# A change to a kernel

A Trainium2 kernel in raw Bass. Each change is traced through the code before it is run; then its result is given, and at the end why.

## The inputs

The reference program's inputs, by name, type and shape:

~~~text
x: float32 [4096, 128]
adj: float32 [4096, 4096]
L0_gnn_t: float32 []
L0_gnn_alpha: float32 []
L0_gnn_beta: float32 []
L1_gnn_kernel: float32 [128, 128]
L1_gnn_bias: float32 [128]
L1_gnn_beta: float32 [4096]
L2_gnn_W: float32 [128, 128]
L2_gnn_b: float32 [128]
L3_gnn_embed: float32 [128, 128]
L3_gnn_layer: float32 [256, 128]
L3_gnn_embed_bias: float32 [128]
L3_gnn_layer_bias: float32 [128]
~~~

## The kernel

This version passes the check below. Parts that the changes do not touch are left out, as marked.

~~~python
from contextlib import ExitStack
import concourse.bass as bass
from concourse import mybir
F32, F16 = mybir.dt.float32, mybir.dt.float16
U8, U16, F8 = mybir.dt.uint8, mybir.dt.uint16, mybir.dt.float8e4
ALU, ACT = mybir.AluOpType, mybir.ActivationFunctionType
N, D = 4096, 128
P = 128
NB = N // P
NP = NB // 2
BC = 4
NCH = NB // BC
CW = BC * P
HALF = N // 2
HPC = 2 * BC
TPH = HALF // 2 // P
NG = 4
GB = NB // NG
RING = 4
Z_AHEAD = 1
EARLY = 2
CAST_AT = [3 * m + r for m in range(HPC) for r in (1, 2)]
TURN_AT = [3 * m + 2 for m in range(HPC)]
PLACE_AT = [3 * m + 8 for m in range(HPC)]
HD_AT = [8 + 3 * m for m in range(NCH)]
H_SCALE = 4096.0
U_SCALE = 16384.0
A_BYTE = 64.0
A_VALUE = 2.0
E_SHIFT = 10.0
LN_EPS, COS_EPS, EPS = 1e-5, 1e-8, 1e-7
MAX_TANH = 1.0 - 1e-6
QUARTERS = ([(0, q) for q in range(7)] + [(1, q) for q in range(7)] + [(0, 7), (1, 7)]
            + [(c, q) for c in range(2, NCH) for q in range(8)])
QUARTERS_3 = ([(c, q) for q4 in ((0, 1, 2, 3), (4, 5), (6, 7)) for c in (0, 1, 2) for q in q4]
              + [(c, q) for c in range(3, NCH) for q in range(8)])
W_01 = [15, 21, 27, 33, 40, 48, 56, 64]
W_AFTER = (W_01, W_01, [15, 21, 29, 36, 47, 52, 63, 68], [19, 21, 28, 34, 41, 49, 57, 64])
T_AFTER = ([w + 5 for w in W_01], (), [20, 26, 37, 43, 54, 59, 70, 75], ())
V_AFTER = tuple([t + 1 for t in ts] for ts in T_AFTER)
def program(nc, x_in, adj, alpha, beta, l1_kernel, l1_bias, l1_beta, l2_w, l2_b, embed, layer,
            embed_bias, layer_bias, out):
    ctx = ExitStack()
    with ctx:
        def sb(name, shape, dt=F32):
            return ctx.enter_context(nc.sbuf_tensor(name, shape, dt))
        def sem(name):
            return ctx.enter_context(nc.semaphore(name))
        ds = bass.ds
        adj_t = sb("adj_t", [P, NP, N], U16)
        adj_u8 = adj_t[:, :, :].bitcast(U8).rearrange("p c (i t) -> p c i t", t=2)
        adj_f8 = adj_t[:, :, :].bitcast(F8).rearrange("p c (i t) -> p c i t", t=2)
        x = sb("x", [P, NB, D])
        LO, HI = 0, 1
        h_a = sb("h_a", [P, NB, 2, D + 2], F16)
        stage = sb("stage", [P, 2, HALF])
        h_c = stage[:, :, :].rearrange("p a n -> p (a n)").bitcast(F16).rearrange(
            "p (k r f) -> p k r f", r=2, f=D)
        u_t = sb("u_t", [P, 2, N], F16)
        hw = u_t[:, :, :].rearrange("p a n -> p (a n)").bitcast(F32).rearrange(
            "p (k f) -> p k f", f=D)
        bytes8 = sb("bytes8", [P, 2, HALF], U8)
        hd_f = bytes8[:, :, :].bitcast(F32)
        ez = sb("ez", [P, RING, CW])
        e_parts = sb("e_parts", [P, 2, RING, CW], F16)
        agg_sb = ez[:, 0, :]
        hf = ez[:, 1, :].rearrange("p (b f) -> p b f", f=D)
        g_f = ez[:, 2:4, :].rearrange("p a (b f) -> p (a b) f", f=D)
        ep = e_parts[:, :, :, :].rearrange("p a r n -> p (a r n)")
        hs = ep[:, 0:2 * CW].rearrange("p (b r f) -> p b r f", r=2, f=D)
        v0 = ep[:, 2 * CW:6 * CW].bitcast(F32).rearrange("p (b f) -> p b f", f=D)
        act_junk = ep[:, 6 * CW:8 * CW].bitcast(F32).rearrange("p (b f) -> p b f", f=D)
        tmp = bytes8[:, 0, :].bitcast(F32).rearrange("p (b f) -> p b f", f=D)
        ht_sb = bytes8[:, 1, :].bitcast(F32)
        h0f = adj_t[:, :, (NCH - 1) * CW:].bitcast(F32).rearrange("p c (t f) -> p c t f", t=2)
        u0f = adj_t[:, :, 5 * CW:6 * CW].bitcast(F32).rearrange("p c (t f) -> p c t f", t=2)
        u0p = adj_t[:, :, 6 * CW:7 * CW].bitcast(F16).rearrange("p c (t r f) -> p c t r f", r=2, t=2)
        kernel_sb = sb("kernel_sb", [D, D])
        w_sb = sb("w_sb", [D, D])
        embed_top = sb("embed_top", [D, 2, D])
        bot_ident = sb("bot_ident", [D, 2, D])
        ident32 = bot_ident[:, 1, :]
        ident16 = sb("ident16", [P, P], F16)
        ident16x2 = sb("ident16x2", [P, P], F16)
        bias_bc = sb("bias_bc", [P, 4, D])
        l1_bias_bc, l2_b_bc, eb_bc, lb_bc = (bias_bc[:, n, :] for n in range(4))
        scal = sb("scal", [P, 12])
        (alpha_c, beta_c, e_alpha, sig_c, sig_h, x_coef, beta_s, shift_c, y2_embed, y2_layer,
         neg_half, half) = (scal[:, n:n + 1] for n in range(12))
        deg_parts = sb("deg_parts", [P, NB, 4])
        cols = sb("cols", [P, 11, NB])
        (deg, dis, inv_deg, inv_beta, d2, l1b, rs0, nb0, sq_h, norm0, run0) = (
            cols[:, n, :] for n in range(11))
        st = sb("st", [P, GB, 6])
        mv = sb("mv", [P, BC, 2])
        mv0 = sb("mv0", [P, NB, 2])
        small = sb("small", [P, 4, BC])
        rec, ve, rs, nb = (small[:, n, :] for n in range(4))
        PB = 2 * BC
        hyp = sb("hyp", [P, 26, PB])
        (n_h, l_h, v_sq, n_v, v_y, a_c, b_c, at_n, at_o, at_t, at_u, at_l, at_w, th_q, th,
         th_a, th_x, x2, a_sq, n_a, n_h2, cat_sq, n_cat, tq, h2_sq, r_a) = (
            hyp[:, n, :] for n in range(26))
        ps_s = ctx.enter_context(nc.psum_tensor("ps_s", [P, 4, CW], F32))
        ps_acc = ctx.enter_context(nc.psum_tensor("ps_acc", [P, 2, CW], F32))
        ps_t = ctx.enter_context(nc.psum_tensor("ps_t", [P, 2, CW], F32))
        ps_t16 = ps_t[:, :, :].bitcast(F16)
        ps_s16 = ps_s[:, :, :].bitcast(F16)
        att_acc = ps_acc[:, :, :].rearrange("p k (b f) -> p (k b) f", b=2)
        w_out = ps_s[:, 0, :].rearrange("p (b f) -> p b f", f=D)
        w_out2 = ps_s[:, :, :].rearrange("p a (b r f) -> p (a b) r f", b=2, r=2)
        prep_out = ps_s[:, 2, :].rearrange("p (b f) -> p b f", f=D)
        prep_out2 = ps_s[:, 2:4, :].rearrange("p a (b r f) -> p (a b) r f", b=2, r=2)
        names = ("params_in stored cast_done turned adj_placed ident_ok sig_e col_ok "
                 "stats_ok rstd_ok scale_ok relu_ok hi_ok sq_ok norm_ok split0_ok u_hi_ok u_ok ut_ps ut_ok "
                 "s_done z_done exp_done ehi_done elo_done e_used acc_free "
                 "pow_in pow_ok hd_sum hd_hi hd_ok agg_done agg_out w_done l_stats l_rstd l_scale "
                 "l_relu l_split ht_ps ht_out prep_done bias_in hw_out x_done h_sq_in n_h_ok v_sq_in n_v_ok "
                 "h2_sq_in n_h2_ok a_sq_in n_a_ok cat_sq_in n_cat_ok "
                 "tanh_in tanh_out ln_in ln_out h2_ok v_ok v_out "
                 "split_g").split()
        S = {n: sem(n) for n in names}
        adj_in = [sem("adj_in0"), sem("adj_in1")]
        x_loaded = [sem(f"x_loaded{n}") for n in range(NG)]
        (params_in, stored, cast_done, turned, adj_placed, ident_ok, sig_e, col_ok,
         stats_ok, rstd_ok, scale_ok, relu_ok, hi_ok, sq_ok, norm_ok, split0_ok, u_hi_ok, u_ok, ut_ps, ut_ok,
         s_done, z_done, exp_done, ehi_done, elo_done, e_used, acc_free,
         pow_in, pow_ok, hd_sum, hd_hi, hd_ok, agg_done, agg_out, w_done, l_stats, l_rstd, l_scale,
         l_relu, l_split, ht_ps, ht_out, prep_done, bias_in, hw_out, x_done, h_sq_in, n_h_ok, v_sq_in, n_v_ok,
         h2_sq_in, n_h2_ok, a_sq_in, n_a_ok, cat_sq_in, n_cat_ok,
         tanh_in, tanh_out, ln_in, ln_out, h2_ok, v_ok, v_out,
         split_g) = (S[n] for n in names)
        adj_rows = adj.rearrange("(c p t) n -> p c t n", p=P, t=2)
        x_view = x_in.rearrange("(c p t) f -> p c t f", p=P, t=2)
        out_view = out.rearrange("(c p t) f -> p c t f", p=P, t=2)
        N_PARAMS = 12
        def parts_of(buf):
            return h_c if buf else h_a[:, :, :, 0:D]
        def hd_of(m):
            return hd_f[:, m % 2, :].rearrange("p (b f) -> p b f", f=D)
        def pairs(ap):
            return ap.rearrange("p (c t) f -> p c t f", t=2)
        block = ctx.enter_context(nc.Block())
        @block.sync
        def _(sp):
# ... lines 146 to 153 left out
            with sp.Fori(0, NCH) as i:
                for m in range(HPC):
                    hh, b = m // BC, m % BC
                    sp.wait_ge(cast_done, HPC * i + m + 1)
                    sp.dma_start(stage[:, m % 2, :],
                                 adj_rows[:, ds(2 * i + b // 2, 1), b % 2, hh * HALF:(hh + 1) * HALF]
                                 .rearrange("p a n -> p (a n)")).then_inc(adj_in[m % 2], 16)
            with sp.Fori(0, NCH) as m:
                sp.wait_ge(x_done, m + 1)
                sp.dma_start(out_view[:, ds(2 * m, 2), :, :], pairs(x[:, ds(BC * m, BC), :])
                             ).then_inc(stored, 16)
            sp.wait_ge(stored, 16 * NCH)
        @block.gpsimd
        def _(pool):
# ... lines 168 to 180 left out
            def power(col, e):
                return g.tensor_tensor(col, col, e.broadcast_to(col.shape), ALU.pow)
            for n in range(NG):
                pool.wait_ge(stats_ok, n + 1)
                power(rs0[:, GB * n:GB * (n + 1)], neg_half).then_inc(rstd_ok, 1)
            def quarter(buf, q):
                return buf[:, 2 * q:2 * q + 2]
            def low_u(q):
                pool.wait_ge(u_hi_ok, q + 1)
                g.tensor_tensor(quarter(u0p, q)[:, :, :, LO, :], quarter(u0f, q),
                                quarter(u0p, q)[:, :, :, HI, :], ALU.subtract).then_inc(u_ok, 1)
            for n in range(NG):
                cols_n = slice(GB * n, GB * (n + 1))
                pool.wait_ge(sq_ok, n + 1)
                g.tensor_tensor(norm0[:, cols_n], sq_h[:, cols_n], half.broadcast_to([P, GB]),
                                ALU.pow).then_inc(norm_ok, 1)
                if n:
# ... lines 198 to 207 left out
            def low_part(s, base):
                pool.wait_ge(ehi_done, base + s + 1)
                g.tensor_tensor(e_parts[:, LO, s % RING, :], ez[:, s % RING, :],
                                e_parts[:, HI, s % RING, :], ALU.subtract).then_inc(elo_done, 1)
            def root_degree(i):
                pool.wait_ge(pow_in, i + 1)
                power(dis[:, ds(BC * i, BC)], neg_half).then_inc(pow_ok, 1)
            with pool.Fori(0, NCH - 1) as i:
                for s in range(NB):
# ... lines 217 to 225 left out
            def rstd(at):
                pool.wait_ge(l_stats, at + 1)
                power(ve, neg_half).then_inc(l_rstd, 1)
            def root(src, dst, ready, done, count):
                pool.wait_ge(ready, count)
                g.tensor_tensor(dst, src, half.broadcast_to(dst.shape), ALU.pow).then_inc(done, 1)
            def of_chunk(cols, par):
                return cols[:, BC * par:BC * (par + 1)]
            with pool.Fori(0, NCH) as m:
                rstd(m)
                pool.wait_ge(l_relu, m + 1)
                g.tensor_tensor(x[:, ds(BC * m, BC), :], x[:, ds(BC * m, BC), :],
                                l1_bias_bc.unsqueeze(1).broadcast_to([P, BC, D]), ALU.add
                                ).then_inc(bias_in, 1)
            with pool.Fori(0, NCH) as m:
                rstd(NCH + m)
            def root_h(m, par):
                root(sq_h[:, ds(BC * m, BC)], of_chunk(n_h, par), h_sq_in, n_h_ok, m + 1)
            def root_v(at, par):
                root(of_chunk(v_sq, par), of_chunk(n_v, par), v_sq_in, n_v_ok, at + 1)
            def roots_of_pair(i):
                for par in (0, 1):
                    root_v(2 * i + par, par)
                for par in (0, 1):
                    root(of_chunk(h2_sq, par), of_chunk(n_h2, par), h2_sq_in, n_h2_ok,
                         2 * i + par + 1)
# ... lines 252 to 268 left out
        def _(act):
            a = nc.scalar
            one = lambda v: v.rearrange("(a n) -> a n", a=1).broadcast_to([P, v.shape[0]])
            for dst, src in ((alpha_c, one(alpha)), (beta_c, one(beta)),
                             (kernel_sb[:, :], l1_kernel), (w_sb[:, :], l2_w),
# ... lines 274 to 280 left out
            def cast_quarter(i, m, r):
                hh, b = m // BC, m % BC
                if r == 0:
                    act.wait_ge(adj_in[m % 2], (HPC // 2 * i + m // 2 + 1) * 16)
                    act.wait_ge(turned, HPC * i + m + 1)
                cut = slice(HALF // 2 * r, HALF // 2 * (r + 1))
                last = a.activation(bytes8[:, m % 2, cut], stage[:, m % 2, cut], ACT.Copy,
                                    scale=A_BYTE,
                                    accum_out=deg_parts[:, ds(BC * i + b, 1), 2 * hh + r])
                if r:
                    last.then_inc(cast_done, 1)
            def cast_half(i, m):
                for r in range(2):
                    cast_quarter(i, m, r)
            def relu_group(n):
                act.wait_ge(scale_ok, n + 1)
                for k in range(GB * n, GB * (n + 1)):
                    last = a.activation(h0f[:, k // 2, k % 2, :], x[:, k, :], ACT.Relu,
                                        bias=nb0[:, k:k + 1], scale=rs0[:, k:k + 1])
                    if k % BC == BC - 1:
                        last.then_inc(relu_ok, 1)
            def put_ut(q):
                act.wait_ge(ut_ps, q + 1)
                a.activation(u_t[:, :, CW * q:CW * (q + 1)],
                             ps_s16[:, q % 4, :].rearrange("p (r i) -> p r i", r=2), ACT.Copy
                             ).then_inc(ut_ok, 1)
# ... lines 307 to 322 left out
            put_ut(7)
            def exp_step(s, base):
                act.wait_ge(z_done, base + s + 1)
                act.wait_ge(elo_done, base + s + 1)
                a.activation(ez[:, s % RING, :], ps_s[:, s % RING, :], ACT.Exp, scale=beta_s,
                             bias=shift_c).then_inc(exp_done, 1)
            act.wait_ge(col_ok, 1)
            with act.Fori(0, NCH - 1) as i:
                for s in range(NB):
                    exp_step(s, NB * i)
                    if s in CAST_AT:
                        m = CAST_AT.index(s)
                        cast_quarter(i + 1, m // 2, m % 2)
            for s in range(NB):
                exp_step(s, NB * (NCH - 1))
                if s in HD_AT:
                    m = HD_AT.index(s)
                    if m == 0:
                        act.wait_ge(pow_ok, NCH)
                    act.wait_ge(hd_sum, m + 1)
                    hd = hd_of(m)
                    for b in range(BC):
                        a.activation(hd[:, b, :], hd[:, b, :], ACT.Copy,
                                     scale=dis[:, BC * m + b:BC * m + b + 1])
                    act.drain()
                    a.activation(h_c[:, BC * m:BC * (m + 1), HI, :], hd, ACT.Copy
                                 ).then_inc(hd_hi, 1)
            def agg_evac(at, par, bank=None):
                act.wait_ge(agg_done, at + 1)
                act.wait_ge(w_done, at + 1)
                a.activation(agg_sb, ps_acc[:, par, :] if bank is None else bank, ACT.Copy,
                             scale=1.0 / (H_SCALE * A_VALUE)).then_inc(agg_out, 1)
            def relu_chunk(m, at):
                act.wait_ge(l_scale, at + 1)
                act.wait_ge(l_split, at + 1)
                for b in range(BC):
                    last = a.activation(hf[:, b, :], x[:, ds(BC * m + b, 1), :]
                                        .rearrange("p a f -> p (a f)"), ACT.Relu,
                                        bias=nb[:, b:b + 1], scale=rs[:, b:b + 1])
                last.then_inc(l_relu, 1)
            def ht_evac(at):
                act.wait_ge(ht_ps, at + 1)
                a.activation(ht_sb, ps_t[:, 0, :], ACT.Copy, scale=1.0 / H_SCALE
                             ).then_inc(ht_out, 1)
            with act.Fori(0, NCH // 2) as i:
                for par in range(2):
                    agg_evac(2 * i + par, par)
                    relu_chunk(2 * i + par, 2 * i + par)
                    ht_evac(2 * i + par)
            with act.Fori(0, NCH // 2) as i:
                for par in range(2):
                    agg_evac(NCH + 2 * i + par, par)
                    relu_chunk(2 * i + par, NCH + 2 * i + par)
            def squares(src, dst, scale=1.0, ready=None, count=0):
                act.drain()
                if ready is not None:
                    act.wait_ge(ready, count)
                for b in range(BC):
                    last = a.activation(act_junk[:, b, :], src(b), ACT.Square, scale=scale,
                                        accum_out=dst(b))
                return last
            def squares_h(m):
                squares(lambda b: hf[:, b, :], lambda b: sq_h[:, ds(BC * m + b, 1)],
                        scale=1.0 / H_SCALE).then_inc(h_sq_in, 1)
            def prep_evac(m, par):
                act.wait_ge(prep_done, NCH + m + 1)
                a.activation(v0[:, BC * par:BC * (par + 1), :], prep_out2[:, :, 0, :], ACT.Copy
                             ).then_inc(v_out, 1)
                squares(lambda b: prep_out2[:, b, 0, :],
                        lambda b: v_sq[:, BC * par + b:BC * par + b + 1]).then_inc(v_sq_in, 1)
                a.activation(hw[:, ds(BC * m, BC), :], prep_out2[:, :, 1, :], ACT.Copy
                             ).then_inc(hw_out, 1)
            def ln_step(k):
                act.wait_ge(ln_in, k)
                a.activation(at_l, at_u, ACT.Ln).then_inc(ln_out, 1)
            def tanh_step(k, src):
                act.wait_ge(tanh_in, k)
                a.activation(th, src, ACT.Tanh).then_inc(tanh_out, 1)
            def squares_h2(i):
                for par in range(2):
                    squares(lambda b: g_f[:, BC * par + b, :],
                            lambda b: h2_sq[:, BC * par + b:BC * par + b + 1],
                            ready=h2_ok, count=2 * i + par + 1
                            ).then_inc(h2_sq_in, 1)
            agg_evac(2 * NCH, 0)
            relu_chunk(0, 2 * NCH)
            squares_h(0)
            agg_evac(2 * NCH + 1, 1)
            ht_evac(NCH)
            relu_chunk(1, 2 * NCH + 1)
            prep_evac(0, 0)
            squares_h(1)
            with act.Fori(0, NCH // 2 - 1) as i:
                m = 2 * i + 2
                ht_evac(NCH + m - 1)
                prep_evac(m - 1, 1)
                ln_step(2 * i + 1)
                tanh_step(i + 1, n_v)
                agg_evac(2 * NCH + m, 0)
                squares_h2(i)
                ln_step(2 * i + 2)
                agg_evac(2 * NCH + m + 1, 1)
                relu_chunk(m, 2 * NCH + m)
                squares_h(m)
                ht_evac(NCH + m)
                relu_chunk(m + 1, 2 * NCH + m + 1)
                prep_evac(m, 0)
                squares_h(m + 1)
            i = NCH // 2 - 1
            ht_evac(2 * NCH - 1)
            prep_evac(NCH - 1, 1)
            ln_step(2 * i + 1)
            tanh_step(i + 1, n_v)
            squares_h2(i)
            ln_step(2 * i + 2)
            def layer3_pair(i, even_bank):
                for par in range(2):
                    agg_evac(3 * NCH + 2 * i + par, par, even_bank if par == 0 else None)
                    squares(lambda b: w_out2[:, BC * par + b, 1, :],
                            lambda b: a_sq[:, BC * par + b:BC * par + b + 1],
                            ready=w_done, count=3 * NCH + 2 * i + par + 2
                            ).then_inc(a_sq_in, 1)
                tanh_step(NCH // 2 + 2 * i + 1, n_a)
                for par in range(2):
                    squares(lambda b: v0[:, BC * par + b, :],
                            lambda b: v_sq[:, BC * par + b:BC * par + b + 1],
                            ready=v_ok, count=2 * i + par + 1
                            ).then_inc(v_sq_in, 1)
                ln_step(NCH + i + 1)
                tanh_step(NCH // 2 + 2 * i + 2, n_v)
            with act.Fori(0, NCH // 4) as j:
                layer3_pair(2 * j, ps_acc[:, 0, :])
                layer3_pair(2 * j + 1, ps_t[:, 1, :])
        @block.vector
        def _(dve):
            v = nc.vector
            def scale0(n):
                g = slice(GB * n, GB * (n + 1))
                dve.wait_ge(rstd_ok, n + 1)
                v.tensor_scalar(rs0[:, g], rs0[:, g], H_SCALE, None, ALU.mult)
                dve.drain()
                v.scalar_tensor_tensor(nb0[:, g], mv0[:, g, 0], -1.0, rs0[:, g], ALU.mult,
                                       ALU.mult).then_inc(scale_ok, 1)
            for n in range(NG):
                dve.wait_ge(x_loaded[n], 16)
                for k in range(GB):
                    v.bn_stats(st[:, k, :], x[:, GB * n + k, :])
                dve.drain()
                for k in range(GB):
                    v.bn_aggr(mv0[:, GB * n + k, :], st[:, k, :])
                dve.drain()
                v.tensor_scalar(rs0[:, GB * n:GB * (n + 1)], mv0[:, GB * n:GB * (n + 1), 1],
                                LN_EPS, None, ALU.add).then_inc(stats_ok, 1)
                if n:
                    scale0(n - 1)
            scale0(NG - 1)
            def high_h(n):
                for q in (2 * n, 2 * n + 1):
                    dve.wait_ge(relu_ok, q + 1)
                    dst = h_a[:, BC * q:BC * (q + 1), :, 0:D].rearrange(
                        "p (c t) r f -> p c t r f", t=2)
                    v.tensor_copy(dst[:, :, :, HI, :], h0f[:, 2 * q:2 * q + 2]
                                  ).then_inc(hi_ok, 1)
                    for b in range(BC):
                        k = BC * q + b
                        h = h0f[:, k // 2, k % 2, :]
                        last = v.scalar_tensor_tensor(g_f[:, k % GB, :], h,
                                                      1.0 / (H_SCALE * H_SCALE), h, ALU.mult,
                                                      ALU.mult, accum_out=sq_h[:, k:k + 1])
                last.then_inc(sq_ok, 1)
                dve.drain()
            run_pairs = run0.rearrange("p (c t) -> p c t", t=2)
            def high_u(n):
                g = slice(GB * n, GB * (n + 1))
                dve.wait_ge(norm_ok, n + 1)
                v.tensor_scalar(run0[:, g], norm0[:, g], COS_EPS, None, ALU.max)
                dve.drain()
                v.reciprocal(run0[:, g], run0[:, g])
                dve.drain()
                v.tensor_scalar(run0[:, g], run0[:, g], U_SCALE / H_SCALE, None, ALU.mult)
                dve.drain()
                quarters = [slice(2 * q, 2 * q + 2) for q in (2 * n, 2 * n + 1)]
                for cs in quarters:
                    v.tensor_tensor(u0f[:, cs], h0f[:, cs], run_pairs[:, cs, :].unsqueeze(3)
                                    .broadcast_to([P, 2, 2, D]), ALU.mult)
                dve.drain()
                for cs in quarters:
                    v.tensor_copy(u0p[:, cs, :, HI, :], u0f[:, cs]).then_inc(u_hi_ok, 1)
            def place(m, col, n):
                hh = m // BC
                dve.wait_ge(turned, n + 3)
                v.tensor_copy(adj_t[:, TPH * hh:TPH * (hh + 1), col],
                              ps_t16[:, m % 2, :].bitcast(U16).rearrange("p (c i) -> p c i", i=P)
                              ).then_inc(adj_placed, 1)
            def place_first(m):
                place(m, slice(P * (m % BC), P * (m % BC + 1)), m)
            def x_minus_h(c, blocks):
                v.scalar_tensor_tensor(pairs(x[:, blocks, :]), h0f[:, c, :, :], x_coef,
                                       pairs(x[:, blocks, :]), ALU.mult, ALU.add)
                dve.drain()
            high_h(0)
            for n in range(1, NG):
# ... lines 525 to 540 left out
            for n, (y, y2) in enumerate(((eb_bc, y2_embed), (lb_bc, y2_layer))):
                v.scalar_tensor_tensor(g_f[:, n, :], y, 1.0, y, ALU.mult, ALU.mult, accum_out=y2)
            dve.drain()
            for m in range(4, HPC):
                place_first(m)
            def z_step(s, base, col, chunk):
                if s % NB == 0:
                    dve.wait_ge(adj_placed, HPC * (chunk + 1) + 2)
                dve.wait_ge(s_done, base + s + 1)
                k = s % NB
                v.tensor_tensor(ps_s[:, s % RING, :], ps_s[:, s % RING, :],
                                adj_u8[:, k // 2, col, k % 2], ALU.mult).then_inc(z_done, 1)
            def high_part(s, base):
                dve.wait_ge(exp_done, base + s + RING + 1)
                dve.wait_ge(e_used, base + s + 1)
                v.tensor_copy(e_parts[:, HI, s % RING, :], ez[:, s % RING, :]
                              ).then_inc(ehi_done, 1)
            def att_tail(i):
                dve.wait_ge(e_used, NB * (i + 1) + RING)
                v.reciprocal(rec, att_acc[:, :, D])
                dve.drain()
                v.tensor_scalar(rec, rec, sig_h, None, ALU.mult)
                dve.drain()
                for b in range(BC):
                    xb = x[:, ds(BC * i + b, 1), :].rearrange("p a f -> p (a f)")
                    last = v.scalar_tensor_tensor(xb, att_acc[:, b, 0:D], rec[:, b:b + 1], xb,
                                                  ALU.mult, ALU.add)
                    if b % 2:
                        last.then_inc(acc_free, 1)
            def degrees(i):
                cut = ds(BC * i, BC)
                dve.wait_ge(adj_placed, HPC * (i + 1) + 2)
                v.tensor_reduce(deg[:, cut], deg_parts[:, cut, :], mybir.AxisListType.X,
                                ALU.add)
                dve.drain()
                v.tensor_scalar(deg[:, cut], deg[:, cut], 1.0 / A_BYTE, None, ALU.mult)
                dve.drain()
                v.tensor_scalar(dis[:, cut], deg[:, cut], 1.0, None, ALU.max
                                ).then_inc(pow_in, 1)
            def hd_low(m):
                dve.wait_ge(hd_hi, m + 1)
                dst = h_c[:, BC * m:BC * (m + 1), :, :]
                v.tensor_tensor(dst[:, :, LO, :], hd_of(m), dst[:, :, HI, :], ALU.subtract
                                ).then_inc(hd_ok, 1)
            for s in range(Z_AHEAD):
                z_step(s, 0, slice(0, CW), 0)
            for s in range(EARLY):
                z_step(s + Z_AHEAD, 0, slice(0, CW), 0)
                high_part(s, 0)
            x_minus_h(slice(NP - 2, NP), slice(NB - BC, NB))
            with dve.Fori(0, NCH - 1) as i:
                for s in range(EARLY, NB + EARLY):
                    if s in PLACE_AT:
                        m = PLACE_AT.index(s)
                        place(m, ds(CW * (i + 1) + P * (m % BC), P), HPC * (i + 1) + m)
                    z_s = s + Z_AHEAD
                    z_step(z_s, NB * i, ds(CW * (i + z_s // NB), CW), i + z_s // NB)
                    high_part(s, NB * i)
                    if s == 16:
                        degrees(i)
                    if s == EARLY + 2:
                        x_minus_h(ds(2 * i, 2), ds(BC * i, BC))
                att_tail(i)
            for s in range(EARLY, NB):
                if s + Z_AHEAD < NB:
                    z_step(s + Z_AHEAD, NB * (NCH - 1), slice(CW * (NCH - 1), N), NCH - 1)
                high_part(s, NB * (NCH - 1))
                if s == EARLY:
# ... lines 609 to 627 left out
            def update_x(col, src, m):
                for b in range(BC):
                    xb = x[:, ds(BC * m + b, 1), :].rearrange("p a f -> p (a f)")
                    v.scalar_tensor_tensor(xb, src[:, b, :], col[:, ds(BC * m + b, 1)], xb,
                                           ALU.mult, ALU.add)
                dve.drain()
            def norm_stats(m):
                for b in range(BC):
                    v.bn_stats(st[:, b, :], x[:, ds(BC * m + b, 1), :]
                               .rearrange("p a f -> p (a f)"))
                dve.drain()
                for b in range(BC):
                    v.bn_aggr(mv[:, b, :], st[:, b, :])
                dve.drain()
                v.tensor_scalar(ve, mv[:, :, 1], LN_EPS, None, ALU.add).then_inc(l_stats, 1)
            def norm_scale(L, m):
                dve.wait_ge(l_rstd, NCH * L + m + 1)
                if L == 1:
                    v.scalar_tensor_tensor(rs, ve, H_SCALE, d2[:, ds(BC * m, BC)],
                                           ALU.mult, ALU.mult)
                else:
                    v.tensor_scalar(rs, ve, H_SCALE, None, ALU.mult)
                dve.drain()
                v.scalar_tensor_tensor(nb, mv[:, :, 0], -1.0, rs, ALU.mult, ALU.mult
                                       ).then_inc(l_scale, 1)
            def split(dst, src, done):
                v.tensor_copy(dst[:, :, HI, :], src)
                dve.drain()
                v.tensor_tensor(dst[:, :, LO, :], src, dst[:, :, HI, :], ALU.subtract
                                ).then_inc(done, 1)
            def split_h(L, m):
                dve.wait_ge(l_relu, NCH * L + m + 1)
                split(hs if L == 2 else parts_of(L % 2)[:, ds(BC * m, BC), :, :], hf, l_split)
            dve.wait_ge(pow_ok, NCH + 1)
            with dve.Fori(0, NCH) as m:
# ... lines 663 to 676 left out
            def atanh_begin(n, factor):
                v.tensor_scalar(at_n, n, EPS, MAX_TANH, ALU.max, ALU.min)
                v.tensor_scalar(n, n, EPS, None, ALU.max)
                dve.drain()
                v.tensor_scalar(at_o, at_n, -1.0, 1.0, ALU.mult, ALU.add)
                dve.drain()
                v.reciprocal(at_o, at_o)
                dve.drain()
                v.scalar_tensor_tensor(at_t, at_n, 2.0, at_o, ALU.mult, ALU.mult)
                dve.drain()
                v.tensor_scalar(at_u, at_t, 1.0, None, ALU.add).then_inc(ln_in, 1)
                dve.drain()
                v.scalar_tensor_tensor(at_w, at_u, -1.0, n, ALU.add, ALU.mult)
                dve.drain()
                v.reciprocal(at_w, at_w)
                dve.drain()
                v.scalar_tensor_tensor(at_w, at_t, 0.5 * factor, at_w, ALU.mult, ALU.mult)
                dve.drain()
            def atanh_end(dst, k):
                dve.wait_ge(ln_out, k)
                v.tensor_tensor(dst, at_l, at_w, ALU.mult)
                dve.drain()
            def dot_with(y, ready, count):
                for par in range(2):
                    dve.wait_ge(ready, count + par + 1)
                    for b in range(BC * par, BC * (par + 1)):
                        v.scalar_tensor_tensor(tmp[:, b % BC, :], v0[:, b, :], 1.0, y,
                                               ALU.mult, ALU.mult, accum_out=v_y[:, b:b + 1])
                    dve.drain()
            def exp_map_add(scale, y2, at, k_tanh):
                dve.wait_ge(n_v_ok, at + 2)
                v.tensor_tensor(n_v, n_v, scale, ALU.mult)
                dve.drain()
                v.tensor_scalar(n_v, n_v, EPS, None, ALU.max).then_inc(tanh_in, 1)
                dve.drain()
                v.reciprocal(th_q, n_v)
                dve.drain()
                v.tensor_tensor(th_q, th_q, scale, ALU.mult)
                dve.drain()
                v.scalar_tensor_tensor(th_a, v_y, 2.0, th_q, ALU.mult, ALU.mult)
                v.tensor_tensor(th_x, v_sq, th_q, ALU.mult)
                dve.drain()
                v.tensor_tensor(th_x, th_x, th_q, ALU.mult)
                dve.drain()
                dve.wait_ge(tanh_out, k_tanh)
                v.tensor_tensor(th_q, th_q, th, ALU.mult)
                v.tensor_tensor(th_a, th_a, th, ALU.mult)
                v.tensor_tensor(th_x, th_x, th, ALU.mult)
                dve.drain()
                v.tensor_tensor(x2, th_x, th, ALU.mult)
                v.tensor_scalar(a_c, th_a, 1.0, None, ALU.add)
                dve.drain()
                v.scalar_tensor_tensor(b_c, x2, y2, a_c, ALU.mult, ALU.add)
                v.scalar_tensor_tensor(th_q, a_c, y2, th_q, ALU.add, ALU.mult)
                v.tensor_scalar(x2, x2, -1.0, 1.0, ALU.mult, ALU.add)
                dve.drain()
                v.tensor_scalar(b_c, b_c, EPS, None, ALU.max)
                dve.drain()
                v.reciprocal(b_c, b_c)
                dve.drain()
                v.tensor_tensor(a_c, th_q, b_c, ALU.mult)
                v.tensor_tensor(b_c, b_c, x2, ALU.mult)
                dve.drain()
            def layer2_x(m):
                dve.wait_ge(w_done, 2 * NCH + m + 2)
                for b in range(BC):
                    v.scalar_tensor_tensor(tmp[:, b, :], w_out[:, b, :],
                                           d2[:, ds(BC * m + b, 1)], l2_b_bc, ALU.mult, ALU.add)
                dve.drain()
                xc = x[:, ds(BC * m, BC), :]
                v.scalar_tensor_tensor(xc, tmp, 0.0, xc, ALU.max, ALU.add)
                dve.drain()
                norm_stats(m)
            def embed_begin(i):
                dve.wait_ge(n_h_ok, 2 * i + 2)
                atanh_begin(n_h, 1.0)
                atanh_end(l_h, 2 * i + 1)
                dot_with(eb_bc, v_out, 2 * i)
                exp_map_add(l_h, y2_embed, 2 * i, i + 1)
                for b in range(PB):
                    v.tensor_scalar(g_f[:, b, :], eb_bc, b_c[:, b:b + 1], None, ALU.mult)
                dve.drain()
                for b in range(PB):
                    last = v.scalar_tensor_tensor(g_f[:, b, :], v0[:, b, :], a_c[:, b:b + 1],
                                                  g_f[:, b, :], ALU.mult, ALU.add)
                    if b % BC == BC - 1:
                        last.then_inc(h2_ok, 1)
            def log_begin(i):
                dve.wait_ge(n_h2_ok, 2 * i + 2)
                atanh_begin(n_h2, H_SCALE)
            def log_end(i):
                atanh_end(l_h, 2 * i + 2)
                for par in range(2):
                    cut = slice(BC * par, BC * (par + 1))
                    v.tensor_tensor(g_f[:, cut, :], g_f[:, cut, :], l_h[:, cut].unsqueeze(2)
                                    .broadcast_to([P, BC, D]), ALU.mult)
                    dve.drain()
                    split(parts_of(0)[:, ds(BC * (2 * i + par), BC), :, :], g_f[:, cut, :],
                          split_g)
            for m in range(2):
                layer2_x(m)
                norm_scale(2, m)
                split_h(2, m)
            with dve.Fori(0, NCH // 2 - 1) as i:
                m = 2 * i + 2
                embed_begin(i)
                layer2_x(m)
                log_begin(i)
                norm_scale(2, m)
                log_end(i)
                split_h(2, m)
                layer2_x(m + 1)
                norm_scale(2, m + 1)
                split_h(2, m + 1)
            embed_begin(NCH // 2 - 1)
            log_begin(NCH // 2 - 1)
            log_end(NCH // 2 - 1)
            with dve.Fori(0, NCH // 2) as i:
                dve.wait_ge(n_a_ok, 2 * i + 2)
                v.tensor_scalar(n_a, n_a, EPS, None, ALU.max).then_inc(tanh_in, 1)
                dve.drain()
                v.reciprocal(r_a, n_a)
                dve.drain()
                v.tensor_tensor(cat_sq, r_a, r_a, ALU.mult)
                dve.drain()
                v.tensor_tensor(cat_sq, cat_sq, a_sq, ALU.mult)
                dve.drain()
                dve.wait_ge(tanh_out, NCH // 2 + 2 * i + 1)
                v.tensor_tensor(tq, th, r_a, ALU.mult)
                v.tensor_tensor(cat_sq, cat_sq, th, ALU.mult)
                dve.drain()
                v.tensor_tensor(cat_sq, cat_sq, th, ALU.mult)
                dve.drain()
                v.tensor_tensor(cat_sq, cat_sq, sq_h[:, ds(PB * i, PB)], ALU.add
                                ).then_inc(cat_sq_in, 1)
                for b in range(PB):
                    last = v.scalar_tensor_tensor(v0[:, b, :], w_out2[:, b, 0, :], tq[:, b:b + 1],
                                                  hw[:, ds(PB * i + b, 1), :]
                                                  .rearrange("p a f -> p (a f)"),
                                                  ALU.mult, ALU.add)
                    if b % BC == BC - 1:
                        last.then_inc(v_ok, 1)
                dve.drain()
                dve.wait_ge(n_cat_ok, i + 1)
                atanh_begin(n_cat, 1.0)
                dot_with(lb_bc, v_ok, 2 * i)
                atanh_end(l_h, NCH + i + 1)
                exp_map_add(l_h, y2_layer, NCH + 2 * i, NCH // 2 + 2 * i + 2)
                for par in range(2):
                    for b in range(BC * par, BC * (par + 1)):
                        xb = x[:, ds(PB * i + b, 1), :].rearrange("p a f -> p (a f)")
                        v.scalar_tensor_tensor(xb, lb_bc, b_c[:, b:b + 1], xb, ALU.mult, ALU.add)
                    dve.drain()
                    for b in range(BC * par, BC * (par + 1)):
                        xb = x[:, ds(PB * i + b, 1), :].rearrange("p a f -> p (a f)")
                        last = v.scalar_tensor_tensor(xb, v0[:, b, :], a_c[:, b:b + 1], xb,
                                                      ALU.mult, ALU.add)
                    last.then_inc(x_done, 1)
        @block.tensor
        def _(pe):
            t = nc.tensor
            pe.wait_ge(ident_ok, 10)
            def turn(m, half_no):
                pe.wait_ge(cast_done, half_no + 3)
                pe.wait_ge(adj_placed, half_no + 1)
                src = bytes8[:, m % 2, :].bitcast(F16)
                for c in range(TPH):
                    last = t.transpose(ps_t16[:, m % 2, P * c:P * (c + 1)],
                                       src[:, P * c:P * (c + 1)], ident16[:, :])
                last.then_inc(turned, 1)
            def turn_u(q):
                pe.wait_ge(u_ok, q + 1)
                if q >= 4:
                    pe.wait_ge(ut_ok, q - 3)
                dst = ps_s16[:, q % 4, :].rearrange("p (r i) -> p r i", r=2)
                for k in range(BC * q, BC * (q + 1)):
                    for r in (LO, HI):
                        last = t.transpose(dst[:, r, P * (k % BC):P * (k % BC + 1)],
                                           u0p[:, k // 2, k % 2, r, :], ident16[:, :])
                last.then_inc(ut_ps, 1)
            turn(0, 0)
            turn(1, 1)
            turn_u(0)
            turn_u(1)
            turn(2, 2)
            turn_u(2)
            turn_u(3)
            turn(3, 3)
            turn(4, 4)
            turn_u(4)
            turn_u(5)
            turn(5, 5)
            turn_u(6)
            turn_u(7)
            turn(6, 6)
            turn(7, 7)
            pe.wait_ge(ut_ok, NCH)
            def scores(s, base, col):
                pe.wait_ge(exp_done, base + s + 1)
                k = s % NB
                for n, (rj, ri) in enumerate(((HI, HI), (HI, LO), (LO, HI))):
                    last = t.matmul(ps_s[:, s % RING, :], u_t[:, rj, P * k:P * (k + 1)],
                                    u_t[:, ri, col], start=(n == 0), stop=(n == 2))
                last.then_inc(s_done, 1)
            def att_products(s, base, i):
                pe.wait_ge(elo_done, base + s + RING + 1)
                for b in range(BC):
# ... lines 884 to 894 left out
            for s in range(RING):
                scores(s, 0, slice(0, CW))
            with pe.Fori(0, NCH - 1) as i:
                for s in range(NB):
# ... lines 899 to 901 left out
                    s_s = s + RING
                    scores(s_s, NB * i, ds(CW * (i + s_s // NB), CW))
                    att_products(s, NB * i, i).then_inc(e_used, 1)
            base = NB * (NCH - 1)
            for s in range(NB):
                if s + RING < NB:
                    scores(s + RING, base, slice(CW * (NCH - 1), N))
                att_products(s, base, NCH - 1).then_inc(e_used, 1)
            pe.wait_ge(params_in, 16 * N_PARAMS)
            def aggregate(L, c, q):
                h = parts_of((L + 1) % 2)
                acc = ps_t[:, 1, :] if L == 3 and c % 4 == 2 else ps_acc[:, c % 2, :]
                if q == 0:
# ... lines 915 to 921 left out
                if c < (3 if L == 3 else 2):
                    ready, n = ((hd_ok, 0), (l_split, 1), (l_split, NCH + 1), (split_g, 0))[L]
                    pe.wait_ge(ready, n + q + 1)
                if L == 2 and q == NB // BC - 1:
# ... lines 926 to 960 left out
            def turn_h(L, m):
                pe.wait_ge(l_split, NCH * L + m + 2)
                for b in range(BC):
                    for r in (LO, HI):
                        src = hs[:, b, r, :] if L == 2 else parts_of(0)[:, BC * m + b, r, :]
                        last = t.matmul(ps_t[:, 0, P * b:P * (b + 1)], src, ident16[:, :],
                                        start=(r == LO), stop=(r == HI))
                last.then_inc(ht_ps, 1)
            def prepare(L, m):
                pe.wait_ge(ht_out, NCH * (L // 2) + m + 1)
                for b in range(BC):
                    if L == 0:
                        last = t.matmul(prep_out[:, b, :], ht_sb[:, P * b:P * (b + 1)],
                                        kernel_sb[:, :], start=True, stop=True)
                    else:
                        last = t.matmul(prep_out2[:, b, :, :], ht_sb[:, P * b:P * (b + 1)],
                                        embed_top[:, :, :], start=True, stop=True)
                last.then_inc(prep_done, 1)
            def small_steps(L, idx):
                for steps, after in ((weights, W_AFTER), (turn_h, T_AFTER), (prepare, V_AFTER)):
                    for m, at in enumerate(after[L]):
                        if at == idx:
                            steps(L, m)
# ... lines 984 to 991 left out
_INS = ["x", "adj", "L0_gnn_alpha", "L0_gnn_beta", "L1_gnn_kernel", "L1_gnn_bias", "L1_gnn_beta",
        "L2_gnn_W", "L2_gnn_b", "L3_gnn_embed", "L3_gnn_layer", "L3_gnn_embed_bias",
        "L3_gnn_layer_bias"]
def kernel(**inputs):
# ... lines 996 to 1000 left out
    for n in _INS:
# ... lines 1002 to 1004 left out
        args.append(nc.dram_tensor(f"in_{n}", v.shape, mybir.dt.from_np(v.dtype),
                                   kind="ExternalInput").ap())
    out = nc.dram_tensor("out_0", (N, D), F32, kind="ExternalOutput").ap()
# ... lines 1008 to 1011 left out
~~~

## The check

Each version is built for the chip and then run in the instruction-level simulator with its race detector on. The run must end, and the outputs must be finite and agree with the reference within bounds. A version can fail by a data race, a semaphore race, a deadlock, NaN or inf, wrong values, a read of memory that it has not written, or a refusal by the build. The simulator fills memory that was never written with NaN and refuses most reads of bytes that still belong to an earlier tile.

## Change 1, to the kernel above

~~~diff
--- before.py
+++ after.py
@@ -35,8 +35,8 @@
 QUARTERS_3 = ([(c, q) for q4 in ((0, 1, 2, 3), (4, 5), (6, 7)) for c in (0, 1, 2) for q in q4]
               + [(c, q) for c in range(3, NCH) for q in range(8)])
 W_01 = [15, 21, 27, 33, 40, 48, 56, 64]
-W_AFTER = (W_01, W_01, [15, 21, 29, 36, 47, 52, 63, 68], [19, 21, 28, 34, 41, 49, 57, 64])
-T_AFTER = ([w + 5 for w in W_01], (), [20, 26, 37, 43, 54, 59, 70, 75], ())
+W_AFTER = (W_01, W_01, [15, 20, 29, 35, 46, 51, 61, 67], [19, 21, 28, 34, 41, 49, 57, 64])
+T_AFTER = ([20, 27, 33, 39, 45, 53, 61, 69], (), [20, 25, 36, 41, 52, 57, 68, 73], ())
 V_AFTER = tuple([t + 1 for t in ts] for ts in T_AFTER)
 def program(nc, x_in, adj, alpha, beta, l1_kernel, l1_bias, l1_beta, l2_w, l2_b, embed, layer,
             embed_bias, layer_bias, out):
@@ -410,13 +410,13 @@
             agg_evac(2 * NCH + 1, 1)
             ht_evac(NCH)
             relu_chunk(1, 2 * NCH + 1)
+            squares_h(1)
             prep_evac(0, 0)
-            squares_h(1)
             with act.Fori(0, NCH // 2 - 1) as i:
                 m = 2 * i + 2
                 ht_evac(NCH + m - 1)
+                ln_step(2 * i + 1)
                 prep_evac(m - 1, 1)
-                ln_step(2 * i + 1)
                 tanh_step(i + 1, n_v)
                 agg_evac(2 * NCH + m, 0)
                 squares_h2(i)
@@ -426,12 +426,12 @@
                 squares_h(m)
                 ht_evac(NCH + m)
                 relu_chunk(m + 1, 2 * NCH + m + 1)
+                squares_h(m + 1)
                 prep_evac(m, 0)
-                squares_h(m + 1)
             i = NCH // 2 - 1
             ht_evac(2 * NCH - 1)
+            ln_step(2 * i + 1)
             prep_evac(NCH - 1, 1)
-            ln_step(2 * i + 1)
             tanh_step(i + 1, n_v)
             squares_h2(i)
             ln_step(2 * i + 2)
@@ -764,15 +764,12 @@
             def log_begin(i):
                 dve.wait_ge(n_h2_ok, 2 * i + 2)
                 atanh_begin(n_h2, H_SCALE)
-            def log_end(i):
-                atanh_end(l_h, 2 * i + 2)
-                for par in range(2):
-                    cut = slice(BC * par, BC * (par + 1))
-                    v.tensor_tensor(g_f[:, cut, :], g_f[:, cut, :], l_h[:, cut].unsqueeze(2)
-                                    .broadcast_to([P, BC, D]), ALU.mult)
-                    dve.drain()
-                    split(parts_of(0)[:, ds(BC * (2 * i + par), BC), :, :], g_f[:, cut, :],
-                          split_g)
+            def log_end(i, par):
+                cut = slice(BC * par, BC * (par + 1))
+                v.tensor_tensor(g_f[:, cut, :], g_f[:, cut, :], l_h[:, cut].unsqueeze(2)
+                                .broadcast_to([P, BC, D]), ALU.mult)
+                dve.drain()
+                split(parts_of(0)[:, ds(BC * (2 * i + par), BC), :, :], g_f[:, cut, :], split_g)
             for m in range(2):
                 layer2_x(m)
                 norm_scale(2, m)
@@ -783,14 +780,18 @@
                 layer2_x(m)
                 log_begin(i)
                 norm_scale(2, m)
-                log_end(i)
+                atanh_end(l_h, 2 * i + 2)
                 split_h(2, m)
                 layer2_x(m + 1)
+                log_end(i, 0)
                 norm_scale(2, m + 1)
+                log_end(i, 1)
                 split_h(2, m + 1)
             embed_begin(NCH // 2 - 1)
             log_begin(NCH // 2 - 1)
-            log_end(NCH // 2 - 1)
+            atanh_end(l_h, NCH)
+            log_end(NCH // 2 - 1, 0)
+            log_end(NCH // 2 - 1, 1)
             with dve.Fori(0, NCH // 2) as i:
                 dve.wait_ge(n_a_ok, 2 * i + 2)
                 v.tensor_scalar(n_a, n_a, EPS, None, ALU.max).then_inc(tanh_in, 1)
~~~

### Trace

1. The hunks, in order.
 - `W_AFTER[2]` and `T_AFTER[0]`, `T_AFTER[2]` change, and `V_AFTER` follows as T+1. This moves the TensorE steps `weights`, `turn_h` and `prepare` (agg_sb, ps_s, ps_t bank 0, ht_sb; semaphores agg_out, w_done, l_split, ht_ps, ht_out, prep_done).
 - ScalarE prologue of layer 2: `squares_h(1)` goes before `prep_evac(0, 0)` (hf, act_junk, sq_h, v0, v_sq, hw).
 - ScalarE loop head: `ln_step(2i+1)` goes before `prep_evac(m-1, 1)` (at_u, at_l).
 - ScalarE loop end: `squares_h(m+1)` goes before `prep_evac(m, 0)`. The epilogue gets the same ln_step move.
 - VectorE: `log_end` loses its `atanh_end` and its loop over par.
 - VectorE callers: `atanh_end(l_h, 2i+2)` stays before `split_h(2, m)`. `log_end(i, 0)` goes after `layer2_x(m+1)`, and `log_end(i, 1)` after `norm_scale(2, m+1)` (g_f, l_h, h_a, split_g).

2. Layer 0 indices. The old T list is `[w + 5 for w in W_01]` = 20, 26, 32, 38, 45, 53, 61, 69. The new list is 20, 27, 33, 39, 45, 53, 61, 69, so V becomes 21, 28, 34, 40, 46, 54, 62, 70. W_01 stays 15, 21, 27, 33, 40, 48, 56, 64. The maxima stay 69 and 70, so no step lies beyond the old range. In `small_steps` the loop runs `(weights, W_AFTER), (turn_h, T_AFTER), (prepare, V_AFTER)`, so at an equal index weights is issued first.
 - idx 20: turn_h(0,0).
 - idx 21: weights(0,1), then prepare(0,0).
 - idx 27: weights(0,2), then turn_h(0,1). The old order was turn_h(0,1) at 26, then weights(0,2) at 27.
 - idx 33: weights(0,3), then turn_h(0,2). The old order was 32, then 33.
 - idx 39: turn_h(0,3); idx 40: weights(0,4).

3. Question: can weights(0,2) be satisfied before turn_h(0,1) is issued? The ScalarE order for layer 0 is `agg_evac(2 * i + par, par)`, `relu_chunk(...)`, `ht_evac(2 * i + par)`. Thus agg_evac(2) is issued only after ht_evac(1). ht_evac(1) opens with `act.wait_ge(ht_ps, at + 1)`, that is ht_ps >= 2. The printed increments of ht_ps come from `last.then_inc(ht_ps, 1)` in turn_h, one per call: turn_h(0,0) gives 1 and turn_h(0,1) gives 2. ScalarE therefore stays at ht_evac(1) until TensorE has run turn_h(0,1).

4. What weights(0,2) needs. Its body is left out, so its wait is not printed. What is printed bounds it. `agg_sb = ez[:, 0, :]` is one buffer, filled by agg_evac alone, with `.then_inc(agg_out, 1)`, and no printed line waits on agg_out. agg_evac itself waits `w_done >= at + 1`, the return edge of that buffer. layer2_x waits `w_done >= 2 * NCH + m + 2`, so w_done carries an offset of one and counts one weights call per chunk. QUARTERS finishes chunk 0 at idx 14 and chunk 2 at idx 23; weights at 15 and 27 are thus chunks 0 and 2. To multiply chunk 2, weights(0,2) must follow the agg_evac(2) that writes agg_sb, so it waits for agg_out to reach 3 in any version that computes chunk 2.

5. The cycle by hand.
 - After idx 21, TensorE has done weights 0 and 1, turn_h 0 and prepare 0; ht_ps = 1.
 - ScalarE has done agg_evac 0, relu 0, ht_evac 0 and agg_evac 1 (agg_out = 2), and runs relu_chunk(1, 1) as its semaphores allow. It then stops at ht_evac(1) with ht_ps = 1 < 2.
 - TensorE runs the quarters to idx 27 and starts weights(0,2), which needs agg_out = 3. agg_out is 2, since agg_evac(2) lies behind ht_evac(1).
 - turn_h(0,1) lies behind weights(0,2) on TensorE.

 Could the tensor queue's reordering let turn_h(0,1) through? The Trainium skill's TensorE page limits the reordering to pulling LDWEIGHTS ahead; MATMULs start and complete in program order. The waiting sequencer does not pass a later step either. Could another engine raise ht_ps or agg_out? The printed VectorE and GpSimd text has no such increment. The cycle is closed: two engines each wait for the other's next instruction.

6. Check against the passing order. Old: turn_h(0,1) at 26 raises ht_ps to 2, ht_evac(1) passes, agg_evac(2) runs and agg_out reaches 3, then weights(0,2) at 27 goes through. All old pairs keep T(m) < W(m+1): 20<21, 26<27, 32<33, 38<40, 45<48, 53<56, 61<64. The new list breaks it at 27 and 33 through the weights-first tie. These are program positions, so timing cannot change them.

7. Layer 2 schedule. W is 15, 20, 29, 35, 46, 51, 61, 67 and T is 20, 25, 36, 41, 52, 57, 68, 73. At idx 20 weights(2,1) precedes turn_h(2,0). Here ScalarE issues agg_evac(2NCH+1) before ht_evac(NCH), so that tie agrees. T(1)=25 and V(1)=26 precede W(2)=29, as ht_evac(NCH+1) and prep_evac(1,1) precede agg_evac(2NCH+2). W(3)=35 precedes T(2)=36, and T(3)=41, V(3)=42 precede W(4)=46. The last group fits too: 67 < 68 < 69, then 73 and 74. No cycle is visible.

8. ScalarE reorder. squares_h(m+1) directly after relu_chunk reads hf just written; `squares` starts with `act.drain()`, which closes it. Then prep_evac ends with the hw copy and ht_evac follows without a drain. Does prepare overwrite prep_out2 under the hw read? prepare waits ht_out from the later ht_evac, on a queue the Trainium skill calls strict FIFO, and relu_chunk's single increment after four activations relies on the same completion order. No data passes between those two instructions.

9. ln_step(2i+1) before prep_evac(m-1,1). It needs ln_in from embed_begin's atanh_begin, after `n_h_ok >= 2i+2`. That count comes from squares_h(m-1), already issued. VectorE asks for v_out only afterwards, in dot_with, so no circular wait arises. The left-out GpSimd order is unchanged.

10. log_end split. l_h is written by atanh_end with a drain, and is next written in embed_begin(i+1), after log_end(i,1). layer2_x and norm_scale use tmp, st, mv, ve, rs, nb and x, none of which overlaps g_f or l_h. split_g still rises 0 then 1 per pair, and h_a is not an operand of layer 2's printed aggregate, which takes parts_of(1). The epilogue's `atanh_end(l_h, NCH)` equals 2·(NCH//2-1)+2 = 8, the last ln_out value.

11. Weighing. The layer 2 moves close on their waits. The layer 0 list produces a wait cycle at idx 27, certain on every schedule given that weights consumes agg_sb, and it would recur at 33. The forecast is that the run stops there before any output, with TensorE in weights(0,2) and ScalarE in ht_evac(1). The only reservation is the unseen wait line in weights.

Verdict before the run: it deadlocks (chance of passing: 5 in 100).

### Result

The version deadlocked.

~~~text
DeadlockException: Deadlock detected!
simulate(): machine quiescent with 7 timeline(s) still parked — deadlock:
  Core 0: PE waits for ACT, ACT waits for PE.
  The program has branches, so an instruction said to be still to come may never run.
  Core 0: PE is stuck at I-5374 (EventSemaphore, just before kernel.py:948): agg_out (Sem133) is 2 and must be >= 3. ACT I-1183 (Activation, kernel.py:353) adds 1 on each pass of its loop, and ACT is stuck in that loop at I-1268; 11 more instructions would add to it.
  Core 0: ACT is stuck at I-1268 (Activation, kernel.py:365): ht_ps (Sem140) is 1 and must be >= 2. PE I-5387 (Matmult, kernel.py:967) would add 1, but comes 12 instructions after I-5374, where PE is stuck; 14 more instructions would add to it.
  Core 0: PL is stuck at I-461 (TensorTensor, kernel.py:182): l_stats (Sem135) is 2 and must be >= 3. DVE I-2760 (TensorScalarPtr, kernel.py:642) adds 1 on each pass of its loop, and DVE is stuck in that loop at I-2784; 5 more instructions would add to it.
  Core 0: SP is stuck at I-7760 (FusedRegOps, just before kernel.py:163): x_done (Sem145) is 0 and must be >= 1. DVE I-3623 (TensorScalarPtr, kernel.py:833) would add 1, but comes 502 instructions after I-2784, where DVE is stuck; 1 more instruction would add to it.
  Core 0: DVE is stuck at I-2784 (EventSemaphore, just before kernel.py:631): prep_done (Sem142) is 1 and must be >= 2. PE I-5400 (Matmult, kernel.py:974) would add 1, but comes 24 instructions after I-5374, where PE is stuck; 14 more instructions would add to it.
~~~

## Trying a fix

Steps 2 to 6 found this fault: PE needs agg_out 3 with 2 present, in `weights(0, 2)` at index 27, while ACT needs ht_ps 2 with 1 present, in `ht_evac(1)`. `turn_h(0, 1)` shares index 27 and comes second; index 33 repeats the tie.

~~~diff
--- before.py
+++ after.py
@@ -37,5 +37,5 @@
 W_01 = [15, 21, 27, 33, 40, 48, 56, 64]
 W_AFTER = (W_01, W_01, [15, 20, 29, 35, 46, 51, 61, 67], [19, 21, 28, 34, 41, 49, 57, 64])
-T_AFTER = ([20, 27, 33, 39, 45, 53, 61, 69], (), [20, 25, 36, 41, 52, 57, 68, 73], ())
+T_AFTER = ([20, 26, 32, 39, 45, 53, 61, 69], (), [20, 25, 36, 41, 52, 57, 68, 73], ())
 V_AFTER = tuple([t + 1 for t in ts] for ts in T_AFTER)
 def program(nc, x_in, adj, alpha, beta, l1_kernel, l1_bias, l1_beta, l2_w, l2_b, embed, layer,
~~~

Turns 1 and 2 now precede weights 2 and 3, at 26 before 27 and 32 before 33. Turn 3 stays at 39, before weights 4 at 40; its prepare shares index 40, the same kind of tie that the passing version has at 27 and 33. The remaining risk is the layer 2 reordering, which the first run never reached, chiefly the `hw` copy followed by `ht_evac` without a drain, and the left-out GpSimd order. Those look sound, so a pass is likely. Chance of passing: 85 in 100.

The patched version passed the check.

The pass confirms that with T(1) = 26 and T(2) = 32 the cycle is gone, and that the untouched reorderings hold in the simulator; the patched version was not run on a chip. The patch cures the fault. It gives up two of the change's index moves for `turn_h` in layer 0, and with them two for `prepare`; T(3) = 39 stays. No other printed pair of T(m) and W(m+1) in that layer ties.

## Why change 1 failed

In layer 0, T(m) must precede W(m+1), and a tie loses, because `small_steps` issues `weights` first and ScalarE has `ht_evac(m)` in front of `agg_evac(m+1)`. Before the change, T one index below W at 27 and 33 protected these lines.

A chip would hang too (not run): ScalarE's queue is strict FIFO, TensorE pulls only LDWEIGHTS ahead, and the Trainium skill names unsatisfiable waits as a cause of hangs.

The trace in hindsight. The forecast was right, by the real cause. Steps 3 to 5 decided it, and the blocked values they gave are those of the message. Step 4 inferred the wait inside the left-out `weights`; I-5374 confirms it.

Step 10 is false in "the last ln_out value": 8 is layer 2's last, while layer 3 runs `ln_step(NCH + i + 1)` up to 12. The argument there does not depend on it.

No second fault was named. The reorderings cleared in steps 7 to 10 stand unchanged in the patched version, which passed; that settles them for the simulator only.

To carry over. When the indices of a static interleaving schedule are edited, work out for each pair of lists which step is issued first, ties included, and set that order against the order in which the other engine's queue performs the evacuations that feed those steps or wait for them.
